# Weight-preparation scratch moved from the second image buffer into the combination buffer, with the start-up sequence reordered across the engines

A Trainium2 kernel in raw Bass, reviewed for correctness before it was run.

## The reference

~~~python
import numpy as np
import jax
import jax.numpy as jnp
def _softmax(x, axis=-1):
    return jax.nn.softmax(x, axis=axis)
def _gelu(x):
    return jax.nn.gelu(x, approximate=True)
def _silu(x):
    return jax.nn.silu(x)
def _sigmoid(x):
    return jax.nn.sigmoid(x)
def _layernorm(x, axis=-1, eps=1e-5):
    m = jnp.mean(x, axis=axis, keepdims=True)
    v = jnp.var(x, axis=axis, keepdims=True)
    return (x - m) / jnp.sqrt(v + eps)
def _scatter_add(tgt, idx, src, axis=0):
    return tgt.at[idx].add(src)
def _segment_sum(src, seg, n):
    return jax.ops.segment_sum(src, seg, n)
kernel_name = 'mk_conv_preact_d1_conv_nchw128_7919fc'
def setup_inputs(seed: int = 0):
    np.random.seed(seed)
    _w = jnp.asarray
    def _rec_inputs():
        import jax
        import jax.numpy as jnp
        _gk = jax.random.key(seed)
        x = -0.0002091 + 1 * jax.random.normal(jax.random.fold_in(_gk, 1), (16, 128, 112, 112), jnp.float32)
        return x
    x = _rec_inputs()
    def _L0_conv_setup():
        import jax, jax.numpy as jnp
        import numpy as np
        BLOCK = 4
        KEEP = 2
        def nm_sparsify_last(t, m=BLOCK, n=KEEP):
            shape = t.shape
            b = t.reshape(-1, m)
            a = jnp.abs(b)
            topv, _ = jax.lax.top_k(a, n)
            thr = topv[:, n - 1:n]
            keep = (a >= thr) & (a != 0.0)
            return jnp.where(keep, b, 0.0).reshape(shape)
        def sparsify_input(x):
            xc = jnp.transpose(x, (0, 2, 3, 1))
            xc = nm_sparsify_last(xc)
            return jnp.transpose(xc, (0, 3, 1, 2))
        def sparsify_weight(w):
            wc = jnp.transpose(w, (0, 2, 3, 1))
            wc = nm_sparsify_last(wc)
            return jnp.transpose(wc, (0, 3, 1, 2))
        key = jax.random.key(seed)
        k1, k2, k3 = jax.random.split(key, 3)
        x = jax.random.normal(k1, (16, 128, 112, 112), dtype=jnp.float32)
        weight = jax.random.normal(k2, (128, 128, 3, 3), dtype=jnp.float32) * 0.05
        bias_p = jax.random.normal(k3, (128,), dtype=jnp.float32)
        return {'x': x, 'weight': weight, 'bias_p': bias_p}
    _L0_conv_all = _L0_conv_setup()
    _L0_conv_in = {k: v for k, v in _L0_conv_all.items() if k in ('weight', 'bias_p', )}
    del _L0_conv_all
    return {
        "x": x,
        "L0_conv_weight": _L0_conv_in["weight"],
        "L0_conv_bias_p": _L0_conv_in["bias_p"],
    }
def reference(x, L0_conv_weight, L0_conv_bias_p):
    import jax
    import jax.numpy as jnp
    def _L0_conv_ref(x, weight, bias_p):
        import jax, jax.numpy as jnp
        import numpy as np
        BLOCK = 4
        KEEP = 2
        def nm_sparsify_last(t, m=BLOCK, n=KEEP):
            shape = t.shape
            b = t.reshape(-1, m)
            a = jnp.abs(b)
            topv, _ = jax.lax.top_k(a, n)
            thr = topv[:, n - 1:n]
            keep = (a >= thr) & (a != 0.0)
            return jnp.where(keep, b, 0.0).reshape(shape)
        def sparsify_input(x):
            xc = jnp.transpose(x, (0, 2, 3, 1))
            xc = nm_sparsify_last(xc)
            return jnp.transpose(xc, (0, 3, 1, 2))
        def sparsify_weight(w):
            wc = jnp.transpose(w, (0, 2, 3, 1))
            wc = nm_sparsify_last(wc)
            return jnp.transpose(wc, (0, 3, 1, 2))
        xs = sparsify_input(x)
        ws = sparsify_weight(weight)
        out = jax.lax.conv_general_dilated(xs, ws, window_strides=(1, 1), padding=((1, 1), (1, 1)), lhs_dilation=(1, 1), rhs_dilation=(1, 1), dimension_numbers=('NCHW', 'OIHW', 'NCHW'), feature_group_count=1)
        return out + bias_p[None, :, None, None]
    def _gn(v, G=32, eps=1e-5):
        B_, C_, H_, W_ = v.shape
        g = v.reshape(B_, G, C_ // G, H_, W_)
        m = jnp.mean(g, axis=(2, 3, 4), keepdims=True)
        s = jnp.var(g, axis=(2, 3, 4), keepdims=True)
        return ((g - m) / jnp.sqrt(s + eps)).reshape(v.shape)
    def _ln_c(v, eps=1e-6):
        m = jnp.mean(v, axis=1, keepdims=True)
        s = jnp.var(v, axis=1, keepdims=True)
        return (v - m) / jnp.sqrt(s + eps)
    def _ln_t(v, eps=1e-5):
        m = jnp.mean(v, axis=-1, keepdims=True)
        s = jnp.var(v, axis=-1, keepdims=True)
        return (v - m) / jnp.sqrt(s + eps)
    def _to_tokens(v):
        B_, C_, H_, W_ = v.shape
        return v.reshape(B_, C_, H_ * W_).transpose(0, 2, 1)
    def _from_tokens(t, like):
        B_, C_, H_, W_ = like.shape
        return t.transpose(0, 2, 1).reshape(B_, C_, H_, W_)
    x = x + _L0_conv_ref(_gn(x), L0_conv_weight, L0_conv_bias_p)
    return x
_drawn_inputs = setup_inputs
def setup_inputs(seed=0):
    import zlib
    import numpy as np
    out = dict(_drawn_inputs(seed))
    spreads = {}
    factors = {}
    for name, (base, spread) in spreads.items():
        noise = np.random.default_rng([zlib.crc32(name.encode()), seed]).standard_normal(out[name].shape)
        drawn = base * np.exp(spread * noise) if base else spread * noise
        out[name] = jnp.asarray(drawn.astype(out[name].dtype))
    for name, factor in factors.items():
        out[name] = (out[name] * factor).astype(out[name].dtype)
    return out
~~~

## The kernel before

This version passed the check below.

~~~python
from contextlib import ExitStack
import numpy as np
import concourse.bass as bass
from concourse import mybir
ALU = mybir.AluOpType
ACT = mybir.ActivationFunctionType
F32 = mybir.dt.float32
F16 = mybir.dt.float16
U32 = mybir.dt.uint32
U8 = mybir.dt.uint8
P = 128
IMAGES, H, W = 16, 112, 112
PIX = H * W
BLOCK = 4
GROUPS = P // BLOCK
TAPS = 9
EPS = 1e-5
CHUNKS = 7
CROWS = H // CHUNKS
CPIX = CROWS * W
QUARTERS = P // GROUPS
QPIX = CPIX // QUARTERS
PAIRS = CROWS // 2
QUADS = 2
QROWS = CROWS // QUADS
QP = QROWS // 2
TPIX = QP * W
BN = 448
BNS = CPIX // BN
DVE_STATS, ACT_STATS = (0, 4, 6), (1, 2, 3, 5)
XSCALE = 128.0
WSCALE = 4096.0
TINY = 2.0 ** -100
MSCALE = 2.0 ** -13
def conv_kernel(nc, x, weight, bias, ident, inject, avg_chan, avg_block, out):
    x_chan = x.rearrange("b c h w -> b c (h w)")
    out_chan = out.rearrange("b c h w -> b c (h w)")
    x_block = x.rearrange("b (g j) h w -> b g j (h w)", j=BLOCK)
    w_rows = weight.rearrange("o c kh kw -> o (c kh kw)")
    bias_col = bias.rearrange("(p a) -> p a", a=1)
    with ExitStack() as ctx:
        def sb(name, shape, dt):
            return ctx.enter_context(nc.sbuf_tensor(name, shape, dt))
        def sem(name):
            return ctx.enter_context(nc.semaphore(name))
        xs = sb("xs", [P, 2, PIX], F32)
        x16 = sb("x16", [P, 2, H + 2, W], F16)
        v16 = sb("v16", [P, 2, 4, 2, PAIRS, W], F16)
        m16 = sb("m16", [P, 2, TPIX], F16)
        xb = sb("xb", [P, BLOCK, QPIX], F32)
        tmp = sb("tmp", [P, BLOCK, QPIX], F32)
        mask_b = sb("mask_b", [P, BLOCK, QPIX], U8)
        mask_c = sb("mask_c", [P, CPIX], U8)
        z = sb("z", [P, CPIX], F32)
        stage = sb("stage", [P, CROWS, W], F32)
        w_hi = sb("w_hi", [P, TAPS, P], F16)
        w_lo = sb("w_lo", [P, 2, 3, P], F16)
        w_sum = sb("w_sum", [P, 2, 2, 3, P], F16)
        ident_s = sb("ident_s", [P, P], F16)
        inject_s = sb("inject_s", [P, 2, P], F16)
        avg_c = sb("avg_c", [P, P], F32)
        avg_b = sb("avg_b", [P, P], F32)
        bias_s = sb("bias_s", [P, 1], F32)
        w_pow = sb("w_pow", [P, 4], F32)
        NBN = 2 * BNS * len(DVE_STATS)
        NACT = len(ACT_STATS)
        tuples = sb("tuples", [P, NBN + NACT, 3], F32)
        act_sums = sb("act_sums", [P, 2, NACT], F32)
        shift = sb("shift", [P, 1], F32)
        tuple_tmp = sb("tuple_tmp", [P, 2, NACT], F32)
        junk = sb("junk", [P, CPIX], F16)
        cstat = sb("cstat", [P, 2], F32)
        small = sb("small", [P, 6], F32)
        params = sb("params", [P, 2, 3], F32)
        banks = ctx.enter_context(nc.psum_tensor("banks", [P, 2, 4, 512], F32))
        w_trans = banks[:, :, :, :].rearrange("p a b n -> p (a b) n").bitcast(F16)
        mean_c_ps = banks[:, 1, 3, TPIX:TPIX + 1]
        mean_b_ps = banks[:, 1, 3, TPIX + 1:TPIX + 2]
        var_ps = banks[:, 0, 3, TPIX:TPIX + 1]
        at = [0]
        def weight_space(n, dt=F32):
            words = n if dt == F32 else n // 2
            at[0] += words
            view = xs[:, 1, at[0] - words:at[0]]
            return view if dt == F32 else view.bitcast(dt)
        WN = P * TAPS
        wraw, wabs, wmask, wsp, wlo32 = (weight_space(WN) for _ in range(5))
        wmin, wmax = weight_space(WN // 2), weight_space(WN // 2)
        whr, wlr = weight_space(WN, F16), weight_space(WN, F16)
        outer = weight_space(WN // 3)
        wsum = [[weight_space(WN // 3, F16) for _ in range(2)] for _ in range(2)]
        by_tap = [v.rearrange("o (c t) -> o t c", t=TAPS) for v in (whr, wlr)]
        by_col = [[wsum[n][m].rearrange("o (c k) -> o k c", k=3) for m in range(2)] for n in range(2)]
        turned = [
            (0, [by_tap[0][:, n, :] for n in range(5)], w_hi[:, 0:5, :]),
            (1, [by_tap[0][:, n, :] for n in range(5, TAPS)], w_hi[:, 5:TAPS, :]),
            (2, [by_tap[1][:, n, :] for n in (0, 1, 2, 6, 7, 8)], w_lo[:, :, :, :].rearrange("p a k o -> p (a k) o")),
            (4, [by_col[0][m][:, k, :] for m in range(2) for k in range(3)],
             w_sum[:, 0].rearrange("p m k o -> p (m k) o")),
            (5, [by_col[1][m][:, k, :] for m in range(2) for k in range(3)],
             w_sum[:, 1].rearrange("p m k o -> p (m k) o"))]
        first_blocks = [xb[:, :, :], stage[:, :, :].rearrange("p h w -> p (h w)").rearrange("p (j n) -> p j n", j=BLOCK),
                        xs[:, 1, PIX - CPIX:PIX].rearrange("p (j n) -> p j n", j=BLOCK), xb[:, :, :]]
        consts_in = sem("consts_in")
        x_loaded = [[sem(f"x_loaded{p}{k}") for k in range(CHUNKS)] for p in range(2)]
        stored = [[sem(f"stored{p}{k}") for k in range(CHUNKS)] for p in range(2)]
        xb_loaded = sem("xb_loaded")
        early_loaded = [sem("early_loaded1"), sem("early_loaded2")]
        zeroed = sem("zeroed")
        w_step = sem("w_step")
        w_abs_done = sem("w_abs_done")
        w_sparse = sem("w_sparse")
        w_split = sem("w_split")
        w_ready = sem("w_ready")
        w_turned = sem("w_turned")
        w_kept = sem("w_kept")
        w_in = sem("w_in")
        bn_done = sem("bn_done")
        shift_kept = sem("shift_kept")
        act_summed = sem("act_summed")
        mean_part = sem("mean_part")
        square_part = sem("square_part")
        tuples_done = sem("tuples_done")
        counts_set = sem("counts_set")
        chan_stats = sem("chan_stats")
        group_mean = sem("group_mean")
        mean_kept = sem("mean_kept")
        negmean_kept = sem("negmean_kept")
        mean_off = sem("mean_off")
        chan_var = sem("chan_var")
        group_var = sem("group_var")
        var_eps = sem("var_eps")
        root = sem("root")
        inv_root = sem("inv_root")
        root_twice = sem("root_twice")
        inv_twice = sem("inv_twice")
        scale_kept = sem("scale_kept")
        abs_done = sem("abs_done")
        pair_min = sem("pair_min")
        pair_max = sem("pair_max")
        max_of_min = sem("max_of_min")
        min_of_max = sem("min_of_max")
        thr_done = sem("thr_done")
        mask_done = sem("mask_done")
        mask_out_done = sem("mask_out_done")
        mask_moved = sem("mask_moved")
        z_done = sem("z_done")
        hi_done = sem("hi_done")
        lo_done = sem("lo_done")
        v_done = sem("v_done")
        m_done = sem("m_done")
        m_kept = sem("m_kept")
        quad_done = sem("quad_done")
        set_free = sem("set_free")
        stage_free = sem("stage_free")
        mask_dram = nc.dram_tensor("mask_dram", (QUARTERS, P * QPIX), U8).ap()
        mask_out = mask_dram.rearrange("q (g n) -> (q g) n", g=GROUPS)
        mask_in = mask_dram.rearrange("q (p n) -> p q n", n=QPIX)
        block = ctx.enter_context(nc.Block())
        def slots(eng, slot):
            def image(i, p):
                b = 2 * i + p
                for s in range(CHUNKS):
                    slot(i, b, p, s, CHUNKS * b + s)
            with eng.Fori(0, IMAGES // 2 - 1) as i:
                image(i, 0)
                image(i, 1)
            image(IMAGES // 2 - 1, 0)
            image(IMAGES // 2 - 1, 1)
        def exists(c):
            return not isinstance(c, int) or c < IMAGES * CHUNKS
        def ahead(i, p, s, n):
            m = CHUNKS * p + s + n
            return i + m // (2 * CHUNKS), m // CHUNKS % 2, m % CHUNKS
        def pix(k):
            return slice(k * CPIX, (k + 1) * CPIX)
        def rows(part, k):
            return x16[:, part, 1 + k * CROWS:1 + (k + 1) * CROWS, :].rearrange("p h w -> p (h w)")
        @block.sync
        def _(sp):
            def load_block(b, k, dst, done):
                for q in range(QUARTERS):
                    px = slice(k * CPIX + q * QPIX, k * CPIX + (q + 1) * QPIX)
                    sp.dma_start(dst[GROUPS * q:GROUPS * (q + 1), :, :], x_block[b, :, :, px]).then_inc(done, 16)
            def move_mask(c, following):
                sp.wait_ge(mask_done, c + 1)
                sp.dma_start(mask_out, mask_b[:, :, :].rearrange("p j n -> p (j n)")).then_inc(mask_out_done, 16)
                if following is not None:
                    load_block(*following, xb[:, :, :], xb_loaded)
                sp.wait_ge(mask_out_done, 16 * (c + 1))
                if isinstance(c, int) and c == 1:
                    sp.wait_ge(z_done, 1)
                sp.dma_start(mask_c[:, :].rearrange("p (q n) -> p q n", q=QUARTERS), mask_in).then_inc(mask_moved, 16)
            sp.dma_start(wraw, w_rows).then_inc(w_in, 16)
            sp.dma_start(bias_s[:, :], bias_col).then_inc(consts_in, 16)
            sp.dma_start(ident_s[:, :], ident).then_inc(consts_in, 16)
            sp.dma_start(inject_s[:, :, :], inject).then_inc(consts_in, 16)
            sp.dma_start(avg_c[:, :], avg_chan).then_inc(consts_in, 16)
            sp.dma_start(avg_b[:, :], avg_block).then_inc(consts_in, 16)
            sp.wait_ge(x_loaded[0][CHUNKS - 3], 16)
            load_block(0, 0, first_blocks[0], xb_loaded)
            load_block(0, 1, first_blocks[1], early_loaded[0])
            load_block(0, 2, first_blocks[2], early_loaded[1])
            move_mask(0, (0, 3))
            sp.wait_ge(mask_moved, 16)
            move_mask(1, None)
            move_mask(2, None)
            move_mask(3, (0, 4))
            def slot(i, b, p, s, t):
                if exists(t + 4):
                    fi, fp, fk = ahead(i, p, s, 5)
                    move_mask(t + 4, (2 * fi + fp, fk) if exists(t + 5) else None)
            slots(sp, slot)
        @block.gpsimd
        def _(pool):
            def tap_row(v, n):
                return v.rearrange("o (c r k) -> o c r k", r=3, k=3)[:, :, n, :]
            steps = [0]
            def step(ins, wait=True):
                steps[0] += 1
                ins.then_inc(w_split, 1)
                if wait:
                    pool.wait_ge(w_split, steps[0])
            def split_weights():
                G = nc.gpsimd
                outer3 = outer.rearrange("o (c k) -> o c k", k=3)
                pool.wait_ge(w_sparse, 1)
                step(G.tensor_scalar(wsp, wsp, w_pow[:, 2:3], WSCALE, ALU.mult, ALU.mult))
                step(G.tensor_copy(whr, wsp))
                step(G.tensor_tensor(wlo32, wsp, whr, ALU.subtract))
                step(G.tensor_copy(wlr, wlo32), wait=False)
                for n, w in enumerate((wsp, wlo32)):
                    step(G.tensor_tensor(outer3, tap_row(w, 0), tap_row(w, 2), ALU.add))
                    for m, op in enumerate((ALU.add, ALU.subtract)):
                        step(G.tensor_tensor(wsum[n][m].rearrange("o (c k) -> o c k", k=3), outer3, tap_row(w, 1), op),
                             wait=m == 1)
                pool.sem_inc(w_ready, 1)
            for k in range(CHUNKS):
                pool.dma_start(xs[:, 0, pix(k)], x_chan[0, :, pix(k)]).then_inc(x_loaded[0][k], 16)
            nc.gpsimd.memset(x16[:, :, 0, :], 0.0).then_inc(zeroed, 1)
            nc.gpsimd.memset(x16[:, :, H + 1, :], 0.0).then_inc(zeroed, 1)
            for n in range(NACT):
                nc.gpsimd.memset(tuples[:, NBN + n, 0:1], float(CPIX)).then_inc(counts_set, 1)
            split_weights()
            pool.wait_ge(w_turned, len(turned))
            for masks, chunks in ((0, (0,)), (1, (4, 1)), (2, (2, 3)), (3, (5, 6))):
                if masks:
                    pool.wait_ge(mask_moved, 16 * masks)
                for k in chunks:
                    pool.dma_start(xs[:, 1, pix(k)], x_chan[1, :, pix(k)]).then_inc(x_loaded[1][k], 16)
            def slot(i, b, p, s, t):
                pool.wait_ge(stage_free, t + 2)
                pool.dma_start(out_chan[b, :, pix(s)], xs[:, p, pix(s)]).then_inc(stored[p][s], 16)
                if exists(t + 2 * CHUNKS):
                    pool.wait_ge(stored[p][s], 16 * (i + 1))
                    pool.dma_start(xs[:, p, pix(s)], x_chan[b + 2, :, pix(s)]).then_inc(x_loaded[p][s], 16)
            slots(pool, slot)
            for p in range(2):
                for k in range(CHUNKS):
                    pool.wait_ge(stored[p][k], 16 * (IMAGES // 2))
        @block.scalar
        def _(act):
            def absolute(c, i, p, k, blk=xb[:, :, :]):
                if isinstance(c, int) and c in (1, 2):
                    act.wait_ge(early_loaded[c - 1], 64)
                elif isinstance(c, int) and c == 0:
                    act.wait_ge(xb_loaded, 64)
                else:
                    act.wait_ge(xb_loaded, 64 * (c - 1))
                if k == 0:
                    act.wait_ge(negmean_kept, 2 * i + p + 1)
                nc.scalar.activation(blk, blk, ACT.Abs, bias=params[:, p, 1:2], scale=1.0).then_inc(abs_done, 1)
            def high(c, i, p, k):
                act.wait_ge(z_done, c + 1)
                if k == 0:
                    act.wait_ge(scale_kept, 2 * i + p + 1)
                nc.scalar.activation(rows(0, k), z[:, :], ACT.Copy, scale=params[:, p, 2:3]).then_inc(hi_done, 1)
            def square_root(n):
                act.wait_ge(var_eps, n + 1)
                nc.scalar.activation(small[:, 3:4], small[:, 2:3], ACT.Sqrt).then_inc(root, 1)
            def keep_m(t, q):
                act.wait_ge(m_done, QUADS * t + q + 1)
                nc.scalar.activation(m16[:, :, :], banks[:, q, 2:4, 0:TPIX], ACT.Copy,
                                     scale=MSCALE).then_inc(m_kept, 1)
            def evacuate(t, q):
                act.wait_ge(quad_done, QUADS * t + q + 1)
                if q == 0:
                    act.wait_ge(stage_free, t + 1)
                dst = stage[:, q * QROWS:(q + 1) * QROWS, :].rearrange("p (r e) w -> p e r w", e=2)
                src = banks[:, q, 0:2, 0:TPIX].rearrange("p e (r w) -> p e r w", w=W)
                nc.scalar.activation(dst, src, ACT.Identity, bias=bias_s[:, 0:1],
                                     scale=w_pow[:, 3:4]).then_inc(set_free, 1)
            def sums(i, p, k, square):
                n = ACT_STATS.index(k)
                if not square:
                    act.wait_ge(x_loaded[p][k], 16 * (i + 1))
                    if n == 0:
                        act.wait_ge(shift_kept, 2 * i + p + 1)
                before = 2 * (NACT * (2 * i + p) + n) + int(square)
                if not isinstance(before, int) or before > 0:
                    act.wait_ge(act_summed, before)
                nc.scalar.activation(junk[:, :], xs[:, p, pix(k)], ACT.Square if square else ACT.Identity,
                                     bias=shift[:, 0:1], scale=1.0,
                                     accum_out=act_sums[:, int(square), n:n + 1]).then_inc(act_summed, 1)
            act.sem_inc(set_free, 2)
            act.wait_ge(w_in, 16)
            nc.scalar.activation(wabs, wraw, ACT.Abs).then_inc(w_abs_done, 1)
            for k in ACT_STATS:
                sums(0, 0, k, False)
                sums(0, 0, k, True)
            absolute(0, 0, 0, 0, first_blocks[0])
            square_root(0)
            absolute(1, 0, 0, 1, first_blocks[1])
            for n, (bank, srcs, dst) in enumerate(turned):
                act.wait_ge(w_turned, n + 1)
                src = w_trans[:, bank, 0:len(srcs) * P].rearrange("p (n o) -> p n o", o=P)
                nc.scalar.activation(dst, src, ACT.Copy).then_inc(w_kept, 1)
            absolute(2, 0, 0, 2, first_blocks[2])
            high(0, 0, 0, 0)
            high(1, 0, 0, 1)
            absolute(3, 0, 0, 3, first_blocks[3])
            high(2, 0, 0, 2)
            for k in ACT_STATS:
                if k < 12 - CHUNKS:
                    sums(0, 1, k, False)
                    sums(0, 1, k, True)
            act.wait_ge(consts_in, 80)
            def slot(i, b, p, s, t):
                stat = ahead(i, p, s, 12)
                summed = exists(t + 12) and stat[2] in ACT_STATS
                keep_m(t, 0)
                if exists(t + 4):
                    absolute(t + 4, *ahead(i, p, s, 4))
                evacuate(t, 0)
                if s == 2 and exists(t + CHUNKS):
                    square_root(b + 1)
                if summed:
                    sums(*stat, False)
                keep_m(t, 1)
                if exists(t + 3):
                    high(t + 3, *ahead(i, p, s, 3))
                if summed:
                    sums(*stat, True)
                evacuate(t, 1)
            slots(act, slot)
        @block.vector
        def _(dve):
            V = nc.vector
            def stats(i, p, k):
                if k not in DVE_STATS:
                    return
                dve.wait_ge(x_loaded[p][k], 16 * (i + 1))
                for m in range(BNS):
                    px = k * CPIX + m * BN
                    at = 2 * (DVE_STATS.index(k) * BNS + m)
                    ins = V.bn_stats(out=tuples[:, at:at + 2, :].rearrange("p a b -> p (a b)"), in_=xs[:, p, px:px + BN])
                ins.then_inc(bn_done, 1)
                if k == 0:
                    dve.wait_ge(bn_done, len(DVE_STATS) * (2 * i + p) + 1)
                    V.tensor_scalar(shift[:, :], tuples[:, 0, 1:2], -1.0, None, ALU.mult).then_inc(shift_kept, 1)
            def finish_tuples(n):
                dve.wait_ge(act_summed, 2 * NACT * (n + 1))
                V.tensor_scalar(tuple_tmp[:, 0, :], act_sums[:, 0, :], 1.0 / CPIX, None, ALU.mult).then_inc(mean_part, 1)
                dve.wait_ge(mean_part, n + 1)
                V.tensor_tensor(tuple_tmp[:, 1, :], act_sums[:, 0, :], tuple_tmp[:, 0, :], ALU.mult).then_inc(square_part, 1)
                V.tensor_scalar(tuples[:, NBN:, 1], tuple_tmp[:, 0, :], shift[:, 0:1], None, ALU.subtract).then_inc(tuples_done, 1)
                dve.wait_ge(square_part, n + 1)
                V.tensor_tensor(tuples[:, NBN:, 2], act_sums[:, 1, :], tuple_tmp[:, 1, :], ALU.subtract).then_inc(tuples_done, 1)
            def tuples_ready(n):
                dve.wait_ge(tuples_done, 2 * (n + 1))
                dve.wait_ge(bn_done, len(DVE_STATS) * (n + 1))
            def channel_stats():
                V.bn_aggr(out=cstat[:, :], in_=tuples[:, :, :].rearrange("p a b -> p (a b)")).then_inc(chan_stats, 1)
            def keep_means(n, p):
                dve.wait_ge(group_mean, n + 1)
                V.tensor_copy(params[:, p, 0:1], mean_c_ps).then_inc(mean_kept, 1)
                V.tensor_scalar(params[:, p, 1:2], mean_b_ps, -1.0, None, ALU.mult).then_inc(negmean_kept, 1)
                dve.wait_ge(mean_kept, n + 1)
                V.tensor_tensor(small[:, 0:1], cstat[:, 0:1], params[:, p, 0:1], ALU.subtract).then_inc(mean_off, 1)
                dve.wait_ge(mean_off, n + 1)
                V.scalar_tensor_tensor(out=small[:, 1:2], in0=small[:, 0:1], scalar=small[:, 0:1],
                                       in1=cstat[:, 1:2], op0=ALU.mult, op1=ALU.add).then_inc(chan_var, 1)
            def keep_var(n):
                dve.wait_ge(group_var, n + 1)
                V.tensor_scalar(small[:, 2:3], var_ps, EPS, None, ALU.add).then_inc(var_eps, 1)
            def keep_scale(n, p):
                dve.wait_ge(root, n + 1)
                V.reciprocal(small[:, 4:5], small[:, 3:4]).then_inc(inv_root, 1)
                dve.wait_ge(inv_root, n + 1)
                V.scalar_tensor_tensor(out=small[:, 5:6], in0=small[:, 2:3], scalar=small[:, 4:5],
                                       in1=small[:, 3:4], op0=ALU.mult, op1=ALU.add).then_inc(root_twice, 1)
                dve.wait_ge(root_twice, n + 1)
                V.reciprocal(small[:, 4:5], small[:, 5:6]).then_inc(inv_twice, 1)
                dve.wait_ge(inv_twice, n + 1)
                V.tensor_scalar(params[:, p, 2:3], small[:, 4:5], 2.0 * XSCALE, None, ALU.mult).then_inc(scale_kept, 1)
            def compare(c, blk=xb[:, :, :]):
                dve.wait_ge(abs_done, c + 1)
                if isinstance(c, int) and 1 <= c < 4:
                    dve.wait_ge(mask_done, c)
                V.tensor_tensor(tmp[:, 0:2, :], blk[:, 0:2, :], blk[:, 2:4, :], ALU.min).then_inc(pair_min, 1)
                V.tensor_tensor(tmp[:, 2:4, :], blk[:, 0:2, :], blk[:, 2:4, :], ALU.max).then_inc(pair_max, 1)
            def threshold(c, blk=xb[:, :, :]):
                dve.wait_ge(pair_min, c + 1)
                V.tensor_tensor(tmp[:, 0, :], tmp[:, 0, :], tmp[:, 1, :], ALU.max).then_inc(max_of_min, 1)
                dve.wait_ge(pair_max, c + 1)
                V.tensor_tensor(tmp[:, 2, :], tmp[:, 2, :], tmp[:, 3, :], ALU.min).then_inc(min_of_max, 1)
                dve.wait_ge(max_of_min, c + 1)
                dve.wait_ge(min_of_max, c + 1)
                V.tensor_tensor(tmp[:, 1, :], tmp[:, 0, :], tmp[:, 2, :], ALU.max).then_inc(thr_done, 1)
                dve.wait_ge(thr_done, c + 1)
                if isinstance(c, int) and c == 1:
                    dve.wait_ge(mask_out_done, 16)
                V.tensor_tensor(mask_b[:, :, :], blk, tmp[:, 1:2, :].to_broadcast([P, BLOCK, QPIX]),
                                ALU.is_ge).then_inc(mask_done, 1)
            def sparse(c, i, p, k):
                dve.wait_ge(mask_moved, 16 * (c + 1))
                if isinstance(c, int) and c == 1:
                    dve.wait_ge(lo_done, c)
                V.scalar_tensor_tensor(out=z[:, :], in0=xs[:, p, pix(k)], scalar=params[:, p, 0:1],
                                       in1=mask_c[:, :], op0=ALU.subtract, op1=ALU.mult).then_inc(z_done, 1)
            def low(c, i, p, k):
                dve.wait_ge(hi_done, c + 1)
                V.scalar_tensor_tensor(out=rows(1, k), in0=z[:, :], scalar=params[:, p, 2:3], in1=rows(0, k),
                                       op0=ALU.mult, op1=ALU.subtract).then_inc(lo_done, 1)
            def combine(c, i, p, k, lows):
                dve.wait_ge(lo_done, lows)
                ring = (p * CHUNKS + k) % 2
                d0, d1, d2, d3 = (x16[:, :, k * CROWS + n:k * CROWS + n + CROWS - 1:2, :] for n in range(4))
                V.tensor_tensor(v16[:, ring, 0], d0, d2, ALU.subtract)
                V.tensor_tensor(v16[:, ring, 1], d1, d2, ALU.add)
                V.tensor_tensor(v16[:, ring, 2], d2, d1, ALU.subtract)
                V.tensor_tensor(v16[:, ring, 3], d3, d1, ALU.subtract).then_inc(v_done, 1)
            def residual(t, k, p):
                dve.wait_ge(set_free, QUADS * (t + 1) + 2)
                V.tensor_tensor(xs[:, p, pix(k)], xs[:, p, pix(k)], stage[:, :, :].rearrange("p h w -> p (h w)"),
                                ALU.add).then_inc(stage_free, 1)
            dve.sem_inc(stage_free, 1)
            steps = [0]
            def step(ins, wait=True):
                steps[0] += 1
                ins.then_inc(w_step, 1)
                if wait:
                    dve.wait_ge(w_step, steps[0])
            def by_four(v):
                return v.rearrange("o (g j t) -> o g j t", j=BLOCK, t=TAPS)
            def by_two(v):
                return v.rearrange("o (g j t) -> o g j t", j=2, t=TAPS)
            w_thr, w_min = by_two(wmin)[:, :, 0, :], by_two(wmax)[:, :, 0, :]
            def sparse_weights():
                dve.wait_ge(w_abs_done, 1)
                step(V.tensor_tensor(by_two(wmin), by_four(wabs)[:, :, 0:2, :], by_four(wabs)[:, :, 2:4, :], ALU.min),
                     wait=False)
                step(V.tensor_tensor(by_two(wmax), by_four(wabs)[:, :, 0:2, :], by_four(wabs)[:, :, 2:4, :], ALU.max))
                step(V.tensor_tensor(w_thr, w_thr, by_two(wmin)[:, :, 1, :], ALU.max), wait=False)
                step(V.tensor_tensor(w_min, w_min, by_two(wmax)[:, :, 1, :], ALU.min))
                step(V.tensor_tensor(w_thr, w_thr, w_min, ALU.max))
                for j in range(BLOCK):
                    step(V.tensor_tensor(by_four(wmask)[:, :, j, :], by_four(wabs)[:, :, j, :], w_thr, ALU.is_ge),
                         wait=False)
                step(V.tensor_reduce(w_pow[:, 0:1], wabs, mybir.AxisListType.X, ALU.max))
                step(V.tensor_tensor(wsp, wraw, wmask, ALU.mult), wait=False)
                step(V.tensor_scalar(w_pow[:, 0:1], w_pow[:, 0:1], TINY, None, ALU.max))
                step(V.tensor_scalar(w_pow[:, 1:2].bitcast(U32), w_pow[:, 0:1].bitcast(U32), 0x7F800000, None,
                                     ALU.bitwise_and))
                step(V.reciprocal(w_pow[:, 2:3], w_pow[:, 1:2]), wait=False)
                step(V.tensor_scalar(w_pow[:, 3:4], w_pow[:, 1:2], 1.0 / (XSCALE * WSCALE), None, ALU.mult))
                dve.sem_inc(w_sparse, 1)
            stats(0, 0, 0)
            sparse_weights()
            stats(0, 0, 4)
            stats(0, 0, 6)
            dve.wait_ge(counts_set, NACT)
            finish_tuples(0)
            tuples_ready(0)
            channel_stats()
            keep_means(0, 0)
            keep_var(0)
            keep_scale(0, 0)
            for c in range(2):
                compare(c, first_blocks[c])
                threshold(c, first_blocks[c])
            sparse(0, 0, 0, 0)
            stats(0, 1, 0)
            dve.wait_ge(zeroed, 2)
            low(0, 0, 0, 0)
            sparse(1, 0, 0, 1)
            compare(2, first_blocks[2])
            low(1, 0, 0, 1)
            combine(0, 0, 0, 0, 2)
            threshold(2, first_blocks[2])
            compare(3, first_blocks[3])
            sparse(2, 0, 0, 2)
            stats(0, 1, 4)
            low(2, 0, 0, 2)
            combine(1, 0, 0, 1, 3)
            threshold(3, first_blocks[3])
            def slot(i, b, p, s, t):
                more = exists(t + CHUNKS)
                if exists(t + 3):
                    sparse(t + 3, *ahead(i, p, s, 3))
                if s == 2 and more:
                    keep_var(b + 1)
                if exists(t + 4):
                    compare(t + 4)
                    threshold(t + 4)
                if s == 2 and more:
                    keep_scale(b + 1, 1 - p)
                if exists(t + 12):
                    stats(*ahead(i, p, s, 12))
                if s == 1 and more:
                    finish_tuples(b + 1)
                    tuples_ready(b + 1)
                if exists(t + 3):
                    low(t + 3, *ahead(i, p, s, 3))
                if s == 1 and more:
                    channel_stats()
                if exists(t + 2):
                    dve.wait_ge(quad_done, QUADS * (t + 1))
                    combine(t + 2, *ahead(i, p, s, 2), t + 4 if exists(t + 3) else t + 3)
                if s == 1 and more:
                    keep_means(b + 1, 1 - p)
                residual(t, s, p)
            slots(dve, slot)
        @block.tensor
        def _(pe):
            def mean_products(n):
                pe.wait_ge(chan_stats, n + 1)
                nc.tensor.matmul(mean_c_ps, avg_c[:, :], cstat[:, 0:1], start=True, stop=True)
                nc.tensor.matmul(mean_b_ps, avg_b[:, :], cstat[:, 0:1], start=True, stop=True).then_inc(group_mean, 1)
            def var_product(n):
                pe.wait_ge(chan_var, n + 1)
                nc.tensor.matmul(var_ps, avg_c[:, :], small[:, 1:2], start=True, stop=True).then_inc(group_var, 1)
            def quad(t, p, s, q, between=None):
                r0 = s * CROWS + q * QROWS
                ring = (p * CHUNKS + s) % 2
                bank = [banks[:, q, n, 0:TPIX].rearrange("p (r w) -> p r w", w=W) for n in range(4)]
                def product(dst, w, src, dx, **flags):
                    u, v = max(0, -dx), min(W, W - dx)
                    return nc.tensor.matmul(dst[:, :, u:v], w, src[:, :, u + dx:v + dx], **flags)
                def correction(dst, kind, lo_w, hi_w, start, stop=False):
                    for dx in (0, -1, 1):
                        for part, w in ((0, lo_w), (1, hi_w)):
                            ins = product(dst, w(dx), v16[:, ring, kind, part, q * QP:(q + 1) * QP, :], dx,
                                          start=start and dx == 0 and part == 0,
                                          stop=stop and dx == 1 and part == 1)
                    return ins
                pe.wait_ge(set_free, QUADS * t + q + 1)
                for m in range(2):
                    ins = correction(bank[2 + m], 1 + m, lambda dx: w_sum[:, 1, m, dx + 1, :],
                                     lambda dx: w_sum[:, 0, m, dx + 1, :], True, True)
                ins.then_inc(m_done, 1)
                if between:
                    between()
                for odd in range(2):
                    for n, (dy, dx) in enumerate(sorted(((dy, dx) for dy in (-1, 0, 1) for dx in (-1, 0, 1)),
                                                        key=lambda d: d != (0, 0))):
                        r = 1 + r0 + odd + dy
                        product(bank[odd], w_hi[:, (dy + 1) * 3 + dx + 1, :], x16[:, 0, r:r + QROWS - 1:2, :], dx,
                                start=n == 0, stop=False)
                    correction(bank[odd], 3 * odd, lambda dx: w_lo[:, odd, dx + 1, :],
                               lambda dx: w_hi[:, 6 * odd + dx + 1, :], False)
                pe.wait_ge(m_kept, QUADS * t + q + 1)
                for odd in range(2):
                    for m in range(2):
                        ins = nc.tensor.matmul(banks[:, q, odd, 0:TPIX], inject_s[:, odd & m, :], m16[:, m, :],
                                               start=False, stop=m == 1)
                ins.then_inc(quad_done, 1)
            pe.wait_ge(consts_in, 80)
            mean_products(0)
            var_product(0)
            pe.wait_ge(w_ready, 1)
            for bank, srcs, dst in turned:
                for n, src in enumerate(srcs):
                    ins = nc.tensor.transpose(w_trans[:, bank, n * P:(n + 1) * P], src, ident_s[:, :])
                ins.then_inc(w_turned, 1)
            pe.wait_ge(w_kept, len(turned))
            pe.wait_ge(var_eps, 1)
            def slot(i, b, p, s, t):
                pe.wait_ge(v_done, t + 1)
                more = exists(t + CHUNKS)
                if s == 3 and more:
                    pe.wait_ge(var_eps, b + 2)
                if s == 2 and more:
                    quad(t, p, s, 0, between=lambda: mean_products(b + 1))
                    var_product(b + 1)
                else:
                    quad(t, p, s, 0)
                quad(t, p, s, 1)
            slots(pe, slot)
_OUT = (IMAGES, P, H, W)
def kernel(x, L0_conv_weight, L0_conv_bias_p):
    import concourse.bacc as bacc
    from concourse.bass_utils import run_bass_kernel_spmd
    nc = bacc.Bacc("TRN2", target_bir_lowering=False, num_devices=1, dynamic_dma_scratch_size=1024)
    chan, spot = np.arange(P), np.arange(P)
    eye = np.eye(P, dtype=np.float16)
    inject = eye * np.float16(0.5 / MSCALE)
    arrays = {
        "x": np.ascontiguousarray(x),
        "weight": np.ascontiguousarray(L0_conv_weight),
        "bias": np.ascontiguousarray(L0_conv_bias_p),
        "ident": eye,
        "inject": np.stack([inject, -inject], axis=1),
        "avg_chan": ((chan[:, None] // BLOCK == spot[None, :] // BLOCK) / BLOCK).astype(np.float32),
        "avg_block": ((chan[:, None] // BLOCK == spot[None, :] % GROUPS) / BLOCK).astype(np.float32),
    }
    args = [nc.dram_tensor(n, a.shape, mybir.dt.from_np(a.dtype), kind="ExternalInput").ap() for n, a in arrays.items()]
    out = nc.dram_tensor("out", _OUT, F32, kind="ExternalOutput").ap()
    conv_kernel(nc, *args, out)
    r = run_bass_kernel_spmd(nc, [arrays], core_ids=[0])
    return r.results[0]["out"]
~~~

## The change

The weight-preparation workspace moves out of `xs[:, 1]` into `v16`, which is idle until the first `combine`. Its views are packed so that dead ones are reused. Second-image chunks can then be loaded before the weights are transposed. The start-up order on Pool, ScalarE and VectorE is rearranged to use that time, and the statistics shift is taken after the first `bn_stats` of chunk 0 instead of after all four.

~~~diff
--- before.py
+++ after.py
@@ -76,20 +76,18 @@
         w_trans = banks[:, :, :, :].rearrange("p a b n -> p (a b) n").bitcast(F16)
         mean_c_ps = banks[:, 1, 3, TPIX:TPIX + 1]
         mean_b_ps = banks[:, 1, 3, TPIX + 1:TPIX + 2]
         var_ps = banks[:, 0, 3, TPIX:TPIX + 1]
-        at = [0]
-        def weight_space(n, dt=F32):
-            words = n if dt == F32 else n // 2
-            at[0] += words
-            view = xs[:, 1, at[0] - words:at[0]]
-            return view if dt == F32 else view.bitcast(dt)
+        weight_space = v16[:, :, :, :, :, :].rearrange("p r v n h w -> p (r v n h w)").bitcast(F32)
         WN = P * TAPS
-        wraw, wabs, wmask, wsp, wlo32 = (weight_space(WN) for _ in range(5))
-        wmin, wmax = weight_space(WN // 2), weight_space(WN // 2)
-        whr, wlr = weight_space(WN, F16), weight_space(WN, F16)
-        outer = weight_space(WN // 3)
-        wsum = [[weight_space(WN // 3, F16) for _ in range(2)] for _ in range(2)]
+        def weight_view(start, n):
+            return weight_space[:, start * WN // 2:start * WN // 2 + n]
+        wraw, wabs, wmask, wsp = (weight_view(n, WN) for n in (0, 2, 4, 6))
+        wmin, wmax = weight_view(8, WN // 2), weight_view(9, WN // 2)
+        whr, wlr = (weight_view(n, WN // 2).bitcast(F16) for n in (10, 11))
+        wlo32, outer = weight_view(2, WN), weight_view(8, WN // 3)
+        wsum = [[weight_view(4 + n, WN // 2)[:, m * WN // 6:(m + 1) * WN // 6].bitcast(F16) for m in range(2)]
+                for n in range(2)]
         by_tap = [v.rearrange("o (c t) -> o t c", t=TAPS) for v in (whr, wlr)]
         by_col = [[wsum[n][m].rearrange("o (c k) -> o k c", k=3) for m in range(2)] for n in range(2)]
         turned = [
             (0, [by_tap[0][:, n, :] for n in range(5)], w_hi[:, 0:5, :]),
@@ -114,8 +112,9 @@
         w_ready = sem("w_ready")
         w_turned = sem("w_turned")
         w_kept = sem("w_kept")
         w_in = sem("w_in")
+        first_done = sem("first_done")
         bn_done = sem("bn_done")
         shift_kept = sem("shift_kept")
         act_summed = sem("act_summed")
         mean_part = sem("mean_part")
@@ -200,9 +199,10 @@
             sp.wait_ge(x_loaded[0][CHUNKS - 3], 16)
             load_block(0, 0, first_blocks[0], xb_loaded)
             load_block(0, 1, first_blocks[1], early_loaded[0])
             load_block(0, 2, first_blocks[2], early_loaded[1])
-            move_mask(0, (0, 3))
+            move_mask(0, None)
+            load_block(0, 3, xb[:, :, :], xb_loaded)
             sp.wait_ge(mask_moved, 16)
             move_mask(1, None)
             move_mask(2, None)
             move_mask(3, (0, 4))
@@ -220,35 +220,42 @@
                 steps[0] += 1
                 ins.then_inc(w_split, 1)
                 if wait:
                     pool.wait_ge(w_split, steps[0])
+            G = nc.gpsimd
             def split_weights():
-                G = nc.gpsimd
-                outer3 = outer.rearrange("o (c k) -> o c k", k=3)
                 pool.wait_ge(w_sparse, 1)
                 step(G.tensor_scalar(wsp, wsp, w_pow[:, 2:3], WSCALE, ALU.mult, ALU.mult))
                 step(G.tensor_copy(whr, wsp))
                 step(G.tensor_tensor(wlo32, wsp, whr, ALU.subtract))
-                step(G.tensor_copy(wlr, wlo32), wait=False)
+                step(G.tensor_copy(wlr, wlo32))
+            def sum_weights():
+                outer3 = outer.rearrange("o (c k) -> o c k", k=3)
                 for n, w in enumerate((wsp, wlo32)):
                     step(G.tensor_tensor(outer3, tap_row(w, 0), tap_row(w, 2), ALU.add))
                     for m, op in enumerate((ALU.add, ALU.subtract)):
                         step(G.tensor_tensor(wsum[n][m].rearrange("o (c k) -> o c k", k=3), outer3, tap_row(w, 1), op),
                              wait=m == 1)
                 pool.sem_inc(w_ready, 1)
+            def second_image(*chunks):
+                for k in chunks:
+                    pool.dma_start(xs[:, 1, pix(k)], x_chan[1, :, pix(k)]).then_inc(x_loaded[1][k], 16)
             for k in range(CHUNKS):
                 pool.dma_start(xs[:, 0, pix(k)], x_chan[0, :, pix(k)]).then_inc(x_loaded[0][k], 16)
             nc.gpsimd.memset(x16[:, :, 0, :], 0.0).then_inc(zeroed, 1)
             nc.gpsimd.memset(x16[:, :, H + 1, :], 0.0).then_inc(zeroed, 1)
             for n in range(NACT):
                 nc.gpsimd.memset(tuples[:, NBN + n, 0:1], float(CPIX)).then_inc(counts_set, 1)
             split_weights()
-            pool.wait_ge(w_turned, len(turned))
-            for masks, chunks in ((0, (0,)), (1, (4, 1)), (2, (2, 3)), (3, (5, 6))):
-                if masks:
-                    pool.wait_ge(mask_moved, 16 * masks)
-                for k in chunks:
-                    pool.dma_start(xs[:, 1, pix(k)], x_chan[1, :, pix(k)]).then_inc(x_loaded[1][k], 16)
+            pool.wait_ge(early_loaded[1], 64)
+            second_image(0, 1)
+            sum_weights()
+            pool.wait_ge(mask_moved, 16)
+            second_image(2)
+            pool.wait_ge(mask_moved, 32)
+            second_image(3, 4)
+            pool.wait_ge(mask_moved, 48)
+            second_image(5, 6)
             def slot(i, b, p, s, t):
                 pool.wait_ge(stage_free, t + 2)
                 pool.dma_start(out_chan[b, :, pix(s)], xs[:, p, pix(s)]).then_inc(stored[p][s], 16)
                 if exists(t + 2 * CHUNKS):
@@ -316,15 +323,16 @@
                 src = w_trans[:, bank, 0:len(srcs) * P].rearrange("p (n o) -> p n o", o=P)
                 nc.scalar.activation(dst, src, ACT.Copy).then_inc(w_kept, 1)
             absolute(2, 0, 0, 2, first_blocks[2])
             high(0, 0, 0, 0)
+            sums(0, 1, 1, False)
+            sums(0, 1, 1, True)
+            absolute(3, 0, 0, 3, first_blocks[3])
             high(1, 0, 0, 1)
-            absolute(3, 0, 0, 3, first_blocks[3])
+            for k in (2, 3):
+                sums(0, 1, k, False)
+                sums(0, 1, k, True)
             high(2, 0, 0, 2)
-            for k in ACT_STATS:
-                if k < 12 - CHUNKS:
-                    sums(0, 1, k, False)
-                    sums(0, 1, k, True)
             act.wait_ge(consts_in, 80)
             def slot(i, b, p, s, t):
                 stat = ahead(i, p, s, 12)
                 summed = exists(t + 12) and stat[2] in ACT_STATS
@@ -345,20 +353,22 @@
             slots(act, slot)
         @block.vector
         def _(dve):
             V = nc.vector
-            def stats(i, p, k):
+            def stats(i, p, k, parts=range(BNS)):
                 if k not in DVE_STATS:
                     return
                 dve.wait_ge(x_loaded[p][k], 16 * (i + 1))
-                for m in range(BNS):
+                for m in parts:
                     px = k * CPIX + m * BN
                     at = 2 * (DVE_STATS.index(k) * BNS + m)
                     ins = V.bn_stats(out=tuples[:, at:at + 2, :].rearrange("p a b -> p (a b)"), in_=xs[:, p, px:px + BN])
-                ins.then_inc(bn_done, 1)
-                if k == 0:
-                    dve.wait_ge(bn_done, len(DVE_STATS) * (2 * i + p) + 1)
-                    V.tensor_scalar(shift[:, :], tuples[:, 0, 1:2], -1.0, None, ALU.mult).then_inc(shift_kept, 1)
+                    if k == 0 and m == 0:
+                        ins.then_inc(first_done, 1)
+                        dve.wait_ge(first_done, 2 * i + p + 1)
+                        V.tensor_scalar(shift[:, :], tuples[:, 0, 1:2], -1.0, None, ALU.mult).then_inc(shift_kept, 1)
+                if m == BNS - 1:
+                    ins.then_inc(bn_done, 1)
             def finish_tuples(n):
                 dve.wait_ge(act_summed, 2 * NACT * (n + 1))
                 V.tensor_scalar(tuple_tmp[:, 0, :], act_sums[:, 0, :], 1.0 / CPIX, None, ALU.mult).then_inc(mean_part, 1)
                 dve.wait_ge(mean_part, n + 1)
@@ -479,22 +489,24 @@
             for c in range(2):
                 compare(c, first_blocks[c])
                 threshold(c, first_blocks[c])
             sparse(0, 0, 0, 0)
-            stats(0, 1, 0)
+            stats(0, 1, 0, (0,))
+            compare(2, first_blocks[2])
             dve.wait_ge(zeroed, 2)
             low(0, 0, 0, 0)
             sparse(1, 0, 0, 1)
-            compare(2, first_blocks[2])
+            threshold(2, first_blocks[2])
             low(1, 0, 0, 1)
+            dve.wait_ge(w_turned, len(turned))
             combine(0, 0, 0, 0, 2)
-            threshold(2, first_blocks[2])
+            sparse(2, 0, 0, 2)
             compare(3, first_blocks[3])
-            sparse(2, 0, 0, 2)
-            stats(0, 1, 4)
             low(2, 0, 0, 2)
             combine(1, 0, 0, 1, 3)
             threshold(3, first_blocks[3])
+            stats(0, 1, 0, range(1, BNS))
+            stats(0, 1, 4)
             def slot(i, b, p, s, t):
                 more = exists(t + CHUNKS)
                 if exists(t + 3):
                     sparse(t + 3, *ahead(i, p, s, 3))
~~~

## The check

The check is the build for the chip, then a run in the instruction-level simulator with its race detector on. The run must end, and the outputs must be finite and agree with the reference within bounds. The ways it can end:

A. it passes
B. a data race: two accesses to the same memory (SBUF, PSUM or DRAM) that nothing orders, a PSUM bank conflict among them
C. a semaphore race: a wait that different increments can meet, or an increment or clear that is not ordered with a wait and can change what the wait sees
D. deadlock or hang: instructions wait on each other for ever, whether the build finds the cycle, the simulator stops, or the run times out
E. NaN or inf turns up in an output or on the way
F. wrong values: finite, but they differ from the reference by more than the check allows
G. a read of memory that was never written or still holds another tile's data, or an access out of bounds
H. the build refuses the kernel: no space, an operand or instruction that the hardware rules do not allow, or a check of the builder such as low-precision accumulation
I. the chip stops the program with an error

## The review, before the run

**Space and overlap in `v16`.** The tile holds 2·4·2·8·112 = 14336 fp16 values, or 7168 fp32 words. The highest view is `weight_view(11, 576)`, which ends at word 6912.
- In units of 576 words: `wraw` 0–2, `wabs` 2–4, `wmask` 4–6, `wsp` 6–8, `wmin` 8, `wmax` 9, `whr` 10, `wlr` 11.
- `wlo32` reuses `wabs`, `outer` (384 words) reuses `wmin`, and `wsum` (2·192 words per n) reuses `wmask`.
- Pool writes these only after `pool.wait_ge(w_sparse, 1)`. The waits on `w_step` are cumulative, so every VectorE read of the old contents has finished by then.
- `wsp` and `wlo32`, still needed by `sum_weights`, are covered by neither `outer` nor `wsum`.

**Release of `v16` to `combine`.** This is the critical new hazard. The last Pool write is followed by a waited step and `w_ready`. TensorE then reads for the transposes and raises `w_turned`. VectorE runs `dve.wait_ge(w_turned, len(turned))` before `combine(0)`, which also covers `combine(1)`. The ScalarE read of `wraw` is ordered by `w_abs_done`.

**`xs[:, 1]`.** Only chunk 6 is occupied early, as `first_blocks[2]`. `second_image(5, 6)` waits for `mask_moved` 48. The third move follows `mask_done` 3, so `absolute(2)`, `compare(2)` and `threshold(2)` are finished. Chunks 0–4 are free from the start.

**Deadlock trace.**
- VectorE stops at `stats(0,1,0,(0,))` for `x_loaded[1][0]`. That needs only `w_sparse` and `early_loaded[1]` = 4·16 = 64.
- `compare(2)` needs `abs_done` 3. ScalarE reaches `absolute(2)` after the five `w_turned` waits, which need `w_ready` and the earlier mean and variance products.
- `low(0)` needs `high(0)`, which directly follows `absolute(2)`.
- `low(1)` needs `high(1)`, behind `sums(0,1,1)` and `absolute(3)`. `shift_kept` 2 is already issued. `xb_loaded` 128 comes from the block load after `move_mask(0, None)`.
- `low(2)` needs `high(2)`, behind the sums of chunks 2 and 3. Their loads need `mask_moved` 16 and 32, both earlier.
- No cycle appears.

**Mask and `z` reuse.**
- `threshold(2)` now follows `sparse(1)` without `low(1)` between them. `mask_done` 3 still comes from a later instruction of the same in-order engine, the ordering the steady slots already use.
- `sparse(1)` has waited for `mask_moved` 32, so `mask_b` and `mask_dram` are free.
- `sparse(2)` overwrites `z` after `combine(0,0,0,0,2)` waited for `lo_done` 2. `low(1)` had waited for `hi_done` 2.
- `mask_done` 4 follows `sparse(2)`, so `mask_c` is safe.

**`tmp` and `xb`.** `compare(3)` waits for `mask_done` 3, after `threshold(2)`. Block 3 enters `xb` after `mask_done` 1. `absolute(3)` waits for 128 and `absolute(4)` for 192, which match.

**Statistics counts.**
- `first_done` rises once per image and is waited for at 2i+p+1.
- `bn_done` rises only at `m == BNS - 1`, so the split chunk 0 still gives one count and three per image.
- `shift` is rewritten only after `finish_tuples` waited for every ScalarE sum of the previous image, and its own read is covered by `tuples_done`.
- The sums of image 1 still start at 8 and proceed as chunks 1, 2, 3, then 5 in slot 0. The `act_summed` chain holds.

**Uninitialised reads and numerics.** `combine` writes every `v16` element TensorE reads, and chunk c+1's first row is ready through `lows`. The arithmetic and the shift value are unchanged. PSUM bank use is unchanged.

**Least trusted place.** The widening `.bitcast(F32)` of an fp16 tile, followed by a narrowing bitcast of its slices, is new; the old code bitcast only to equal or narrower types. The flattened row is contiguous and even, and every slice starts on a whole word, so it should build. Next is the happens-before chain from Pool through TensorE to `combine`, which closes.

A 88%, B 4%, C 1%, D 2%, E 0.5%, F 1%, G 0.5%, H 2.5%, I 0.5%

Forecast: A

## The result

The version passed the check.

## Which parts matter

Each of these was run through the same check:

- the change without its part at lines 353 to 360 (from `for m in range(BNS):`) of the kernel before: failed with a data race ("RaceCondition: Single-core race (core 0) / READ(tuples) without proper synchronization with prior op WRITE(tuples) which is DVE instruction #86, but this READ is only synchronized with DVE instructions through #84. / Prior Instruction I-1764 : DVE BNStats wait:S[x_loaded10]>=16 out=[dt.float32@tuples_set:[[84, 128], [1, 6]]] in=[dt.float32@xs_set+12544:[[25088, 128], [1, 448]]] ")

## Why

**Split statistics (decided by a run).** The start-up now calls `stats(0, 1, 0, (0,))` early and `stats(0, 1, 0, range(1, BNS))` later. The new body runs only the named parts. It raises `first_done` only in `if k == 0 and m == 0:` and `bn_done` only in `if m == BNS - 1:`, so both calls together add one to each.

With the old body put back, `parts` is ignored and each call does all four `bn_stats`, one `bn_done` increment and one `shift` read. The wait for image 1 is `len(DVE_STATS) * (2 * i + p) + 1` = 4. Image 0 gives 3 and the first call gives 4. In the second call the wait is therefore already met, and the `shift` read is not ordered behind the new write.

The tool text fits. Counting VectorE instructions in that variant without waits and `sem_inc`, from 1:
- `threshold(3, first_blocks[3])` ends at 85.
- Its `thr_done` wait covers instruction 84.
- The first `bn_stats` of the second call is 86.

The report names write #86 and synchronisation only through #84. Its input, `xs_set+12544`, is the start of `xs[:, 1]`.

In the passing version `dve.wait_ge(first_done, 2 * i + p + 1)` is met only by the write it guards. `bn_done` reaches 6 for `tuples_ready(1)`: 3 from image 0, then chunks 0, 4 and 6 of image 1.

**`v16` as workspace.** VectorE's `combine` is the first writer after the weights. Before it stands `dve.wait_ge(w_turned, len(turned))`. TensorE raises `w_turned` after its transposes, which wait for `w_ready`. Pool raises that after a last waited step, and step counts are cumulative. ScalarE's read of `wraw` is closed by `w_abs_done`. By reading, the same order also comes through ScalarE: `combine(0)` waits for `lo_done` 2, `low(1)` waits for `hi_done` 2, and `high(1)` stands after ScalarE's own five `w_turned` waits. The explicit wait states that order directly; with neither path, `combine` could overwrite weights still to be transposed (not run).

**Packing.** `v16` has 7168 words per partition and the last view ends at 12·576 = 6912. The aliases `wlo32` on `wabs`, `outer` on `wmin` and `wsum` on `wmask` are written only after `pool.wait_ge(w_sparse, 1)`. That increment follows VectorE's last waited step. Placing `wlo32` or `outer` on `wsp`, which `sum_weights` still reads, would have given wrong weights (not run).

**Second image in `xs[:, 1]`.** Only chunk 6 is in early use, as `first_blocks[2]`. `second_image(5, 6)` waits for `mask_moved` 48, which needs `mask_done` 3, the last instruction of `threshold(2)`. Loading chunk 6 before `threshold(2)` has finished could overwrite block 2 while it is still needed (not run).

**`z`, `mask_b` and `tmp`.**
- `sparse(2)` now follows `combine(0, 0, 0, 0, 2)`, whose wait is `lo_done` 2. `low(1)` had itself waited for `hi_done` 2.
- `threshold(2)` rewrites `mask_b` after `sparse(1)` waited for `mask_moved` 32.
- `compare(3)` waits for `mask_done` 3 before reusing `tmp`.

**No cycle.** VectorE's early wait is on `x_loaded[1][0]`. Pool issues that load after `w_sparse` and `early_loaded[1]` = 64. VectorE raised `w_sparse` earlier in its own code, and SP needs nothing later from VectorE to load block 2.

**Not settled.** Only the statistics part was left out in a run. The other orderings rest on the pass and on reading.

## On a chip

The simulator pass does not show that the chip's `ACT.Sqrt` gives the simulator's values. The Trainium skill's ScalarE page reports up to 58 ULP of error for it in [1,2), and `keep_scale` refines the root once in the code. The pass also says nothing about the speed the reordering is meant to gain; nothing shown measures it.

## The review in hindsight

The forecast was right. The step that matters most against the run is the line that `bn_done` "rises only at `m == BNS - 1`, so the split chunk 0 still gives one count and three per image". That property is what the reverted body lacks, and there the run fails.

The review checked this as a total over the image. It did not add that a surplus increment would let the `shift` read pass its wait on an old count, which is how the failure appeared. Its named place of least trust, the widening bitcast, built without complaint.

The `v16` release chain through `w_turned` was traced fully and agrees with the code.

## What to carry to other kernels

When a helper that signals a semaphore is split into several calls, count its increments over all the calls and check that no wait can be met before the write it guards has completed. One surplus increment can let a later cumulative wait pass on an old count, and the read behind it can then be unordered with its write even on the same engine. The Trainium skill's VectorE page says that the drain between two consecutive Vector instructions does not make a read after a write safe. The same page measured that one instruction in between removed the stale read; in the failing variant three `bn_stats` stand between, so the report shows a missing order, not an observed wrong value.
